# A change to a kernel

A Trainium2 kernel in Tile. Each change is traced through the code before it is run; then its result is given, and at the end why.

## The inputs

The reference program's inputs, by name, type and shape:

~~~text
L0_attn_x: float32 [4, 2048, 256]
L0_attn_w_qkv: float32 [768, 256]
L0_attn_w_out: float32 [256, 256]
L0_ffn_w_router: float32 [8, 256]
L0_ffn_w_gate: float32 [512, 256]
L0_ffn_w_down: float32 [8, 256, 512]
L0_c: float32 [4, 256]
L0_wmod: float32 [256, 1536]
~~~

## The kernel

This version passes the check below. Parts that the changes do not touch are left out, as marked.

~~~python
import math
from contextlib import ExitStack
import concourse.bass as bass
import concourse.tile as tile
from concourse import mybir
from concourse.masks import make_identity, make_upper_triangular
from concourse._compat import with_exitstack
F32 = mybir.dt.float32
AF = mybir.ActivationFunctionType
ALU = mybir.AluOpType
AX = mybir.AxisListType
P = 128
NB, L, D = 4, 2048, 256
DH = 16
NE = 8
HID = 512
N = NB * L
# ... lines 18 to 23 stand in the diff
NF = HID // P
LN_EPS = 1e-5
DEN_EPS = 1e-6
# ... lines 27 to 32 stand in the diff
TPE = CAP // P
BLOCKS = [(0, TPE % 4)] * (TPE % 4 > 0) + [(i, 4) for i in range(TPE % 4, TPE, 4)]
@with_exitstack
def adaln_block(ctx: ExitStack, tc, x, wqkvT, woutT, wrT, wgT, wdT, cT, wmod, out):
# ... lines 37 to 47 stand in the diff
    def load_x(g):
        xs[g] = xpool.tile([P, NT, D], F32, tag="x", name=f"x_{g}")
# ... lines 50 to 55 stand in the diff
    ones_g = const.tile([P, G], F32, name="ones_g")
    hsel = const.tile([P, HPH], F32, name="hsel")
    par = const.tile([P, 2], F32, name="par")
    tri8 = const.tile([P, NE, NE], F32, name="tri8")
    hpick = const.tile([P, NH, 32], F32, name="hpick")
    spread = const.tile([P, NH * HPH, DH], F32, name="spread")
    mhalf = const.tile([P, 2 * NT], F32, name="mhalf")
    vpads = [const.tile([P, NT, D // 32, 3, DH], F32, name=f"vpad{i}") for i in range(2)]
    slots = tc.dram_tile([SLOTS, W], F32, name="slots")
    mod_d = tc.dram_tile([NB, 4, D], F32, name="mod_d")
    free = const.tile([P, W], F32, name="free")
    tok0 = const.tile([P, NT], F32, name="tok0")
    eoff = const.tile([P, NE], F32, name="eoff")
    wqkv_sb = const.tile([P, NH, 3 * D], F32, name="wqkv_sb")
    wout_sb = const.tile([P, NH, D], F32, name="wout_sb")
    wr_sb = const.tile([P, NH, NE], F32, name="wr_sb")
    wg_sb = const.tile([P, NH, HID], F32, name="wg_sb")
    wr32 = const.tile([P, NH, 32], F32, name="wr32")
    modc = const.tile([P, 4, NH, NB], F32, name="modc")
    modr = const.tile([P, NB, 3, D], F32, name="modr")
    ps_sc = tokens.enter_context(tc.tile_pool(name="ps_sc", bufs=1, space=PSUM))
    ps_o = tokens.enter_context(tc.tile_pool(name="ps_o", bufs=1, space=PSUM))
    w1 = tokens.enter_context(tc.tile_pool(name="w1", bufs=1))
    w2 = tokens.enter_context(tc.tile_pool(name="w2", bufs=2))
    w4 = tokens.enter_context(tc.tile_pool(name="w4", bufs=4))
    small = tokens.enter_context(tc.tile_pool(name="small", bufs=2))
    setup = ExitStack()
    sp = setup.enter_context(tc.tile_pool(name="setup", bufs=1))
    hrows = []
    def constants_first():
        nc.gpsimd.memset(mhalf, -0.5)
        make_identity(nc, ident)
        nc.gpsimd.memset(free, 0.0)
        nc.gpsimd.memset(free[:, O_TOK : O_TOK + 1], FAR)
    def constants_heads():
        nc.gpsimd.memset(ones_g, 1.0)
        nc.gpsimd.memset(hsel, 1.0)
        nc.gpsimd.affine_select(
            out=hsel, in_=hsel, compare_op=ALU.is_ge, fill=0.0, base=0,
            pattern=[[-DH, HPH]], channel_multiplier=1,
        )
        nc.gpsimd.affine_select(
            out=hsel, in_=hsel, compare_op=ALU.is_ge, fill=0.0, base=DH - 1,
            pattern=[[DH, HPH]], channel_multiplier=-1,
        )
        for q in range(2):
            nc.vector.tensor_reduce(par[:, q : q + 1], hsel[:, q::2], AX.X, ALU.add)
        nc.gpsimd.memset(hpick, 0.0)
        for h in range(NH):
            nc.gpsimd.tensor_copy(hpick[:, h, h * HPH : (h + 1) * HPH], hsel)
    def constants_spread():
        nc.vector.tensor_reduce(mod32, ident.rearrange("p (j e) -> p e j", e=32), AX.X, ALU.add)
# ... lines 108 to 113 stand in the diff
        nc.gpsimd.tensor_copy(wr32[:, :, :NE], wr_sb)
        nc.gpsimd.memset(tri8, 1.0)
        nc.gpsimd.affine_select(
            out=tri8, in_=tri8, compare_op=ALU.is_gt, fill=0.0, base=0,
            pattern=[[1, NE], [-1, NE]], channel_multiplier=0,
        )
        nc.gpsimd.iota(
            tok0, pattern=[[P, NT]], base=0, channel_multiplier=1, allow_small_or_imprecise_dtypes=True
        )
        nc.gpsimd.iota(
            eoff, pattern=[[CAP, NE]], base=-1, channel_multiplier=0, allow_small_or_imprecise_dtypes=True
        )
    c_sb = sp.tile([P, NH, NB], F32, name="c_sb")
    wmod_sb = sp.tile([P, NH, 6 * D], F32, name="wmod_sb")
    sc = sp.tile([P, NH, NB], F32, name="sc")
# ... lines 129 to 140 left out
    def silu_c():
        th = sp.tile([P, NH, NB], F32, name="th_c")
        nc.scalar.activation(th, c_sb, AF.Tanh, scale=0.5)
        nc.vector.scalar_tensor_tensor(sc, th, 1.0, c_sb, ALU.add, ALU.mult)
        nc.vector.tensor_scalar(sc, sc, 0.5, None, ALU.mult)
    def modulation_columns(which, at):
        pc = bank(f"pc_{at}")
        for i, m in enumerate(which):
            for h in range(NH):
                o = (i * NH + h) * NB
                for k in range(NH):
                    nc.tensor.matmul(
                        pc[:, o : o + NB],
                        wmod_sb[:, k, m * D + h * P : m * D + (h + 1) * P],
                        sc[:, k, :],
                        start=(k == 0),
                        stop=(k == NH - 1),
                    )
        n = NH * NB
        for i in range(2):
            nc.vector.tensor_scalar(
                modc[:, at + i].rearrange("p h b -> p (h b)"), pc[:, i * n : (i + 1) * n], float(i), None, ALU.add
# ... lines 163 to 169 stand in the diff
                    pg[:NB, n * D : (n + 1) * D], sc[:, k, :], wmod_sb[:, k, m * D : (m + 1) * D],
                    start=(k == 0), stop=(k == NH - 1),
                )
        return pg
    def gate_rows(pg):
        sgn = sp.tile([NB, 2 * D], F32, name="sgn")
        neg = sp.tile([NB, 2 * D], F32, name="neg")
        nc.vector.tensor_scalar(sgn, pg[:NB, :], 0.0, 2.0, ALU.is_ge, ALU.mult)
        nc.vector.tensor_scalar(neg, pg[:NB, :], -1.0, 0.25, ALU.mult, ALU.max)
        nc.vector.tensor_tensor(neg, neg, pg[:NB, :], ALU.max)
        nc.vector.scalar_tensor_tensor(
            mod_rows[:, 0::3, :], sgn.rearrange("b (a d) -> b a d", d=D), -1.0,
            neg.rearrange("b (a d) -> b a d", d=D), ALU.add, ALU.mult,
        )
        for i in (0, 3):
            nc.sync.dma_start(mod_d[:, i, :], mod_rows[:, i, :])
        for b in range(NB):
            nc.sync.dma_start(modr[:, b, 0, :], mod_d[b : b + 1, 0, :].to_broadcast([P, D]))
    def norm_rows(pg):
        nc.vector.tensor_scalar(mod_rows[:, 1, :], pg[:NB, :D], 1.0, None, ALU.add)
        nc.vector.tensor_copy(mod_rows[:, 2, :], pg[:NB, D:])
        nc.sync.dma_start(mod_d[:, 1:3, :], mod_rows[:, 1:3, :])
        for b in range(NB):
            nc.sync.dma_start(modr[:, b, 1:3, :], mod_d[b : b + 1, 1:3, :].to_broadcast([P, 2, D]))
    def token_rows():
        setup.close()
        hpool = tokens.enter_context(tc.tile_pool(name="hpool", bufs=1))
        for i in range(HB):
            hr = hpool.tile([P, NT, W], F32, name=f"hrow{i}")
            nc.gpsimd.memset(hr[:, :, O_TOK:], 0.0)
            hrows.append(hr)
    def after(later, earlier):
        for e in earlier:
            tc.add_manual_dep(
                later.ins, e.ins.name, mybir.DependencyInfo(mybir.DependencyClass.Sync, mybir.DependencyReason.DATA),
                reason="rows in DRAM",
            )
    def apart(inst, group, join=True):
# ... lines 208 to 214 stand in the diff
        for j in range(NT):
            nc.scalar.activation(xn[:, j, :], xs[g][:, j, :], AF.Identity, accum_out=sm[:, j : j + 1])
        nm = G_["nm"] = small.tile([P, 2 * NT], F32, tag="nm", name=f"nm_{g}")
        nc.gpsimd.tensor_scalar(nm[:, NT:], sm, -1.0 / D, None, ALU.mult)
    def second_moments(g):
        nm = G_.setdefault("nm", None)
        if nm is None:
            nm = G_["nm"] = small.tile([P, 2 * NT], F32, tag="nm", name=f"nm2_{g}")
        mv = small.tile([P, NT, 2], F32, tag="mvm", name=f"mvm_{g}")
        for j in range(NT):
            nc.vector.bn_aggr(mv[:, j, :], G_["stm"][:, j, :])
        ve = G_["ve"] = small.tile([P, 2 * NT], F32, tag="ve", name=f"ve_{g}")
        nc.gpsimd.tensor_scalar(ve[:, :NT], mv[:, :, 1], LN_EPS, None, ALU.add)
        nc.gpsimd.tensor_scalar(nm[:, :NT], mv[:, :, 0], -1.0, None, ALU.mult)
    def deviations(m, a):
        nm = G_.pop("nm")
        ve = G_.pop("ve", None)
        lo, hi = 0 if m is not None else NT, 2 * NT if a is not None else NT
        if ve is None:
            ve = small.tile([P, 2 * NT], F32, tag="ve", name=f"vea_{a}")
        if a is not None:
# ... lines 236 to 242 left out
            nc.gpsimd.tensor_scalar(ve[:, NT:], sq, 1.0 / D, LN_EPS, ALU.mult, ALU.add)
        rstd = small.tile([P, 2 * NT], F32, tag="rstd", name=f"rstd_{m}_{a}")
        nc.gpsimd.tensor_tensor(rstd[:, lo:hi], ve[:, lo:hi], mhalf[:, lo:hi], ALU.pow)
        nmr = small.tile([P, 2 * NT], F32, tag="nmr", name=f"nmr_{m}_{a}")
        nc.gpsimd.tensor_tensor(nmr[:, lo:hi], nm[:, lo:hi], rstd[:, lo:hi], ALU.mult)
# ... lines 248 to 253 left out
    def spread_of(part, which="m"):
        g, j0, n = part
        st = G_["stm"]
        mv = small.tile([P, NT, 2], F32, tag="mvm", name=f"mvm_{g}_{j0}")
        for j in range(n):
            nc.vector.bn_aggr(mv[:, j, :], st[:, j0 + j, :])
        ve = small.tile([P, NT], F32, tag="vem", name=f"vem_{g}_{j0}")
        nc.gpsimd.tensor_scalar(ve[:, :n], mv[:, :n, 1], LN_EPS, None, ALU.add)
        rstd = small.tile([P, NT], F32, tag="rstdm", name=f"rstdm_{g}_{j0}")
        nc.gpsimd.tensor_tensor(rstd[:, :n], ve[:, :n], mhalf[:, :n], ALU.pow)
        nm = small.tile([P, NT], F32, tag="nmm", name=f"nmm_{g}_{j0}")
        nc.gpsimd.tensor_scalar(nm[:, :n], mv[:, :n, 0], -1.0, None, ALU.mult)
        nmr = small.tile([P, NT], F32, tag="nmrm", name=f"nmrm_{g}_{j0}")
        nc.gpsimd.tensor_tensor(nmr[:, :n], nm[:, :n], rstd[:, :n], ALU.mult)
        G_["ns", which] = nmr, rstd
    def normalise(part, which, src, dst):
        g, j0, n = part
        nmr, rstd = G_.pop(("ns", which))
        for j in range(n):
            nc.scalar.activation(
                dst[:, j0 + j, :], src[:, j0 + j, :], AF.Identity, bias=nmr[:, j : j + 1], scale=rstd[:, j : j + 1]
            )
    def to_features(part, which, m):
        g, j0, n = part
        b = g // GPB
        xn = G_.pop(("xna", g)) if which == "a" else hrows[g % HB]
        hT = w1.tile([P, NH, G], F32, tag=f"hT{which}", name=f"hT{which}_{g}_{j0}")
        for h in range(NH):
            pt = bank(f"pt{which}_{g}_{h}_{j0}")
            for j in range(n):
                nc.tensor.transpose(pt[:, j * P : (j + 1) * P], xn[:, j0 + j, h * P : (h + 1) * P], ident)
# ... lines 285 to 289 left out
    def project(g, name, h, o, bufs, later=False):
        if h == 0:
            G_[name, g] = w2.tile([P, NH, G], F32, tag=name, name=f"{name}_{g}", bufs=bufs)
        hT, dst = G_["hTa", g], G_[name, g]
        pq = bank(f"p{name}_{g}_{h}")
# ... lines 295 to 298 left out
        ex = w2.tile([P, G], F32, tag="ex", name=f"ex{name}_{g}_{h}")
# ... lines 300 to 304 left out
        return nc.vector.scalar_tensor_tensor(dst[:, h, :], ex, 1.0, dst[:, h, :], ALU.min, ALU.add)
    def finish_keys(g):
        for h in range(NH):
            kT, ex = G_["k", g], G_.pop(("ex", g, h))
            nc.vector.scalar_tensor_tensor(kT[:, h, :], ex, 1.0, kT[:, h, :], ALU.min, ALU.add)
    def values(g, j):
        hT, vp = G_["hTa", g], vpads[g % 2]
        pv = bank(f"pv_{g}_{j}")
# ... lines 313 to 321 left out
        for i in range(2):
            nc.scalar.copy(
                vp[:, j + i, :, 0::2, :],
                pv[:, i * D : (i + 1) * D].rearrange("p (a q e) -> p a q e", q=2, e=DH),
            )
    def keys_by_token(g):
        kT = G_["k", g]
        kk = G_["kk", g] = w2.tile([P, NT, NH, P], F32, tag="kk", name=f"kk_{g}")
        for j in range(0, NT, 2):
            pk = bank(f"pk_{g}_{j}")
            for i in range(2):
                for h in range(NH):
                    nc.tensor.transpose(
                        pk[:, (i * NH + h) * P : (i * NH + h + 1) * P],
                        kT[:, h, (j + i) * P : (j + i + 1) * P],
                        ident,
                    )
            inst = nc.scalar.copy(kk[:, j : j + 2].rearrange("p j h s -> p (j h s)"), pk)
        return inst
    def running_keys(g, hs):
        kT = G_["k", g]
        if 0 in hs:
            G_["zc", g] = w2.tile([P, NH, G], F32, tag="zc", name=f"zc_{g}")
            G_["qs", g] = w2.tile([P, NH, G], F32, tag="qs", name=f"qs_{g}")
        zc = G_["zc", g]
        for h in hs:
            nc.vector.tensor_tensor_scan(
                zc[:, h, :], ones_g, kT[:, h, :],
                0.0 if g % GPB == 0 else G_["zc", g - 1][:, h, G - 1 : G],
                ALU.mult, ALU.add,
            )
# ... lines 353 to 367 stand in the diff
        return inst
# ... lines 369 to 379 stand in the diff
                )
# ... lines 381 to 387 stand in the diff
        if 0 in hs:
            G_["qeo", g] = w2.tile([P, NH, 2, G], F32, tag="qeo", name=f"qeo_{g}")
        qeo = G_["qeo", g]
        for h in hs:
            for q in range(2):
# ... lines 393 to 489 stand in the diff
        g, j0, n = part
        b, hr = g // GPB, hrows[g % HB]
        if j0 == 0:
            if g % GPB < HB:
                for j in range(NT):
                    nc.sync.dma_start(
                        hr[:, j, O_GB : O_GB + D], mod_d[b : b + 1, 3, :].to_broadcast([P, D])
                    )
            nc.gpsimd.tensor_scalar(hr[:, :, O_TOK], tok0, float(g * G), None, ALU.add)
        normalise(part, "m", xs[g], hr[:, :, :D])
    def scale_rows(part):
        g, j0, n = part
        h = hrows[g % HB][:, j0 : j0 + n, :D]
        nc.gpsimd.tensor_tensor(h, h, modr[:, g // GPB, 1, :].unsqueeze(1).to_broadcast([P, n, D]), ALU.mult)
    def shift_rows(part):
        g, j0, n = part
        h = hrows[g % HB][:, j0 : j0 + n, :D]
        nc.vector.tensor_tensor(h, h, modr[:, g // GPB, 2, :].unsqueeze(1).to_broadcast([P, n, D]), ALU.add)
    def rows_back(part):
        g, j0, n = part
        hT, hr = G_["hTm", g], hrows[g % HB]
        for j in range(0, n, 2):
            pb = bank(f"pb_{g}_{j0 + j}")
            for i in range(2):
                for h in range(NH):
                    nc.tensor.transpose(
# ... lines 516 to 525 stand in the diff
                    pl[32 * j : 32 * j + 32, :P], wr32[:, k, :], hT[:, k, j * P : (j + 1) * P],
                    start=(k == 0), stop=(k == NH - 1),
                )
        lgT = small.tile([P, P], F32, tag="lgT", name=f"lgT_{g}_{j0}")
        nc.scalar.copy(lgT[: 32 * n, :], pl[: 32 * n, :P])
        G_["lgT", part] = lgT
# ... lines 532 to 538 stand in the diff
        if ("lt", part) not in G_:
            logits_by_token(part)
        lt = G_.pop(("lt", part))
        lg = lt[:, : 32 * n].rearrange("p (j e) -> p j e", j=n)[:, :, :NE]
        def tile_(name, shape, **kw):
            return small.tile([P, NT] + shape, F32, tag=name, name=f"{name}_{g}_{j0}", **kw)[:, :n]
        def wide(t):
            return t.unsqueeze(2).to_broadcast([P, n, NE])
        mx = tile_("mx", [])
        nc.vector.tensor_reduce(mx, lg, AX.X, ALU.max)
        gt_ = tile_("gates", [NE])
        nc.vector.tensor_tensor(gt_, lg, wide(mx), ALU.subtract)
        nc.scalar.activation(gt_, gt_, AF.Exp)
        sm = tile_("sm", [])
        nc.vector.tensor_reduce(sm, gt_, AX.X, ALU.add)
        nc.vector.reciprocal(sm, sm)
        nc.vector.tensor_tensor(gt_, gt_, wide(sm), ALU.mult)
        shape = [P, n, NE, NE]
        other = gt_.unsqueeze(2).to_broadcast(shape)
        own = gt_.unsqueeze(3).to_broadcast(shape)
        ahead = tile_("ahead", [NE, NE], bufs=1)
        nc.vector.tensor_tensor(ahead, other, own, ALU.is_gt)
        tie = tile_("tie", [NE, NE], bufs=1)
        nc.vector.tensor_tensor(tie, other, own, ALU.is_equal)
        nc.vector.tensor_tensor(tie, tie, tri8.unsqueeze(1).to_broadcast(shape), ALU.mult)
        nc.vector.tensor_tensor(ahead, ahead, tie, ALU.add)
        mask = tile_("mask", [NE])
        rank = tile_("rank", [NE])
        nc.vector.tensor_reduce(rank, ahead, AX.X, ALU.add)
        nc.vector.tensor_scalar(mask, rank, 1.5, None, ALU.is_lt)
        cnt = small.tile([P, NT + 1, NE], F32, tag="cnt", name=f"cnt_{g}_{j0}")
        if "cnt" not in state:
            count.memset(cnt[:, 0, :], 0.0)
        else:
            count.tensor_copy(cnt[:, 0, :], state["cnt"])
        for j in range(n):
# ... lines 575 to 584 stand in the diff
        )
        pos = small.tile([P, NT * NE], F32, tag="pos", name=f"pos_{g}_{j0}")
        nc.scalar.copy(pos[:, : n * NE], pp[:, : n * NE])
        G_["pos", part] = pos
    def dispatch(part):
        g, j0, n = part
        gt_, mask, rank, cnt = G_.pop(("route", part))
        hr, pp = hrows[g % HB], G_.pop(("pos", part))[:, : n * NE]
        def tile_(name, shape):
            return small.tile([P, NT] + shape, F32, tag=name, name=f"{name}_{g}_{j0}")[:, :n]
        def wide(t):
            return t.unsqueeze(2).to_broadcast([P, n, NE])
        flat = gt_.rearrange("p j e -> p (j e)")
        slot = tile_("slot", [NE])
        sflat = slot.rearrange("p j e -> p (j e)")
        nc.vector.tensor_scalar(sflat, pp, float(CAP) + 0.5, FAR, ALU.is_gt, ALU.mult)
        nc.vector.tensor_tensor(sflat, sflat, pp, ALU.add)
        nc.vector.tensor_tensor(slot, slot, eoff.unsqueeze(1).to_broadcast([P, n, NE]), ALU.add)
        keep = tile_("keep", [NE])
        kflat = keep.rearrange("p j e -> p (j e)")
        nc.vector.scalar_tensor_tensor(
            kflat, pp, float(CAP) + 0.5, mask.rearrange("p j e -> p (j e)"), ALU.is_lt, ALU.mult
        )
        nc.vector.tensor_tensor(flat, flat, kflat, ALU.mult)
        s2 = tile_("s2", [])
        nc.vector.tensor_reduce(s2, gt_, AX.X, ALU.add)
        nc.vector.tensor_scalar(s2, s2, GATE_EPS, None, ALU.add)
        nc.vector.reciprocal(s2, s2)
        nc.vector.scalar_tensor_tensor(
            hr[:, j0 : j0 + n, O_CW : O_CW + NE], gt_, 0.5, wide(s2), ALU.mult, ALU.mult
        )
        idx = small.tile([P, 2, NT], I32, tag="idx", name=f"idx_{g}_{j0}")
        sel = tile_("sel", [NE])
        own_slot = small.tile([P, 2, NT], F32, tag="own_slot", name=f"own_slot_{g}_{j0}")
        for c in range(2):
            nc.vector.scalar_tensor_tensor(sel, rank, float(c), slot, ALU.is_equal, ALU.mult)
            nc.vector.tensor_reduce(own_slot[:, c, :n], sel, AX.X, ALU.add)
        nc.vector.tensor_copy(idx[:, :, :n], own_slot[:, :, :n])
        G_["idx", part] = idx
    def free_slots(i, then):
        for e in range(NE):
            at = e * CAP + i * P
            init = nc.sync.dma_start(slots[at : at + P, :], free)
            apart(init, "to_slots", join=False)
            after(init, [then])
    def send(part, lo, hi):
        g, j0, n = part
        idx, hr = G_["idx", part], hrows[g % HB]
        for i in range(lo, hi):
            j, c = divmod(i, 2)
            row = nc.gpsimd.indirect_dma_start(
                out=slots[:, :],
                out_offset=bass.IndirectOffsetOnAxis(ap=idx[:, c, j : j + 1], axis=0),
                in_=hr[:, j0 + j, :],
                in_offset=None,
                bounds_check=SLOTS - 1,
                oob_is_err=False,
            )
            apart(row, "to_slots")
            to_slots.append(row)
# ... lines 645 to 649 left out
    def load_rows(b):
        e, i, n = blocks[b]
        rows[b] = e7.tile([P, 4, W], F32, tag="rows", name=f"rows_{b}")
        at = e * CAP + i * P
        load = nc.sync.dma_start(
            rows[b][:, :n, :], slots[at : at + n * P, :].rearrange("(j p) w -> p j w", p=P)
# ... lines 656 to 661 left out
    def block_features(b, h):
# ... lines 663 to 665 left out
        pt = bank(f"pte_{b}_{h}")
# ... lines 667 to 670 left out
        nc.scalar.copy(hTs[b][:, h, : n * P], pt[:, : n * P])
    def gate(b, f):
# ... lines 673 to 675 left out
        ph = ps_m.tile([P, 512], F32, tag="mbank", name=f"ph_{b}_{f}")
# ... lines 677 to 681 left out
        th = e2.tile([P, G], F32, tag="th", name=f"th_{b}_{f}")
        nc.scalar.activation(th[:, :m], ph[:, :m], AF.Tanh, scale=0.5)
        nc.vector.scalar_tensor_tensor(hids[b][:, f, :m], th[:, :m], 1.0, ph[:, :m], ALU.add, ALU.mult)
    def down(b, j):
        e, i, n = blocks[b]
        pe = ps_e.tile([P, 512], F32, tag="pe", name=f"pe_{b}_{j}")
# ... lines 688 to 692 left out
        y = e7.tile([P, D], F32, tag="y", name=f"y_{b}_{j}")
        nc.vector.scalar_tensor_tensor(
            y, pe[:, :D], rows[b][:, j, O_CW + e : O_CW + e + 1], rows[b][:, j, O_GB : O_GB + D],
            ALU.mult, ALU.mult,
        )
        put = nc.gpsimd.indirect_dma_start(
# ... lines 699 to 704 left out
            compute_op=ALU.add,
# ... lines 706 to 709 left out
    NG = N // G
    ET = mybir.EngineType
    with tc.manual_schedule(engines={ET.PE, ET.Activation, ET.DVE, ET.Pool}):
        def first_norm(g):
            G_["xna", g] = w1.tile([P, NT, D], F32, tag="xna", name=f"xna_{g}")
# ... lines 715 to 724 left out
        for vp in vpads:
            nc.vector.memset(vp, 0.0)
# ... lines 727 to 747 left out
        out_bank("po_first")
        last = None
        for s in range(NG * NT + 1):
            g, j = divmod(s, NT)
            tail = s >= (NG - 1) * NT
            nxt = g + 1 if g + 1 < NG else None
            nrm = g + 2 if g + 2 < NG else None
            far = g + 3 if g + 3 < NG else None
            prv = (g - 1, 0, NT) if g >= 1 and not tail else None
            old = (g - 2, 0, NT) if g >= 2 and not tail else None
            early = g == NG - 2
            def done(last=last):
                if last is not None:
                    project_out(*last)
                    if last[1] == NT - 1:
                        added[0].append(nc.sync.dma_start(og[last[0]], xs[last[0]]))
            if g < NG:
# ... lines 765 to 781 stand in the diff
                t = s - (NG - 1) * NT
                if t == 0:
                    done()
                    spread_of(p14)
                    second_norm(p14)
                    send(p13, 0, 4)
                elif t == 1:
                    done()
                    to_features(p14, "m", 2)
                    send(p13, 4, 8)
                    logits(p14)
                elif t == 2:
                    logits_by_token(p14)
                    rows_back(p14)
# ... lines 796 to 799 left out
                elif t == 3:
                    positions(p14)
                    done()
                    to_features(p15a, "m", 2)
                    dispatch(p14)
                    logits(p15a)
                    send(p14, 0, 4)
                else:
                    logits_by_token(p15a)
                    rows_back(p15a)
                    done()
                    spread_of(p15b)
                    ranks(p15a, nc.vector)
                    second_norm(p15b)
                    send(p14, 4, 8)
                    positions(p15a)
                    to_features(p15b, "m", 2)
                    dispatch(p15a)
                    logits(p15b)
                    logits_by_token(p15b)
                    rows_back(p15b)
                    send(p15a, 0, 4)
                    ranks(p15b, nc.vector)
# ... lines 823 to 830 stand in the diff
                gated_out(0)
                sums(2)
                load_x(3)
            elif s == 2:
                modulation_columns((3, 4), 2)
                token_rows()
            if tail:
                pass
            elif j == 0:
                if nxt is not None:
                    project(nxt, "q", 0, 0, 1)
                done()
                if prv is not None:
                    second_moments(prv[0])
                if nxt is not None:
                    project(nxt, "q", 1, 0, 1)
                if nrm is not None or prv is not None:
# ... lines 848 to 880 stand in the diff
                    logits_by_token(prv)
                    scale_rows(prv)
                    send(old, 0, 4)
                elif prv is not None:
                    second_norm(prv)
                if nrm is not None:
                    to_features((nrm, 0, NT), "a", 0)
                done()
                if nxt is not None:
# ... lines 890 to 897 stand in the diff
                if nxt is not None:
                    heads_apart(nxt, (0,))
                if nrm is not None:
                    project(nrm, "k", 0, D, 2, later=True)
                if nxt is not None:
                    heads_apart(nxt, (1,))
                if prv is not None and not early:
                    logits_by_token(prv)
                    ranks(prv)
                done()
                if early:
                    send(old, 4, 8)
                    positions(prv)
                    dispatch(prv)
                    shift_rows(prv)
                if nrm is not None:
                    project(nrm, "k", 1, D, 2, later=True)
                if nrm is not None:
                    finish_keys(nrm)
                if g % GPB == GPB - 1 and g + 1 < NG:
                    gated_out(g // GPB + 1)
                if far is not None:
                    sums(far)
# ... lines 921 to 927 stand in the diff
    ps_e = ctx.enter_context(tc.tile_pool(name="ps_e", bufs=3, space=PSUM))
    e2 = ctx.enter_context(tc.tile_pool(name="e2", bufs=2))
    e3 = ctx.enter_context(tc.tile_pool(name="e3", bufs=3))
    e7 = ctx.enter_context(tc.tile_pool(name="e7", bufs=7))
    nb, per = len(blocks), len(BLOCKS)
    with tc.manual_schedule(engines={ET.PE, ET.Activation, ET.DVE, ET.Pool}):
        for e in range(2):
            load_weights(e)
        for b in range(2 * per):
            load_rows(b)
        for b in range(2):
            numbers(b)
        for h in range(NH):
            block_features(0, h)
# ... lines 942 to 981 left out
~~~

## The check

Each version is built for the chip and then run in the instruction-level simulator with its race detector on. The run must end, and the outputs must be finite and agree with the reference within bounds. A version can fail by a data race, a semaphore race, a deadlock, NaN or inf, wrong values, a read of memory that it has not written, or a refusal by the build. The simulator fills memory that was never written with NaN and refuses most reads of bytes that still belong to an earlier tile. Tile gives a tile its slot at its first write; tiles of one tag take their slots in the order in which the code first writes them, while other ready work may be reordered; a deadlock over slots is found when the kernel is built.

## Change 1, to the kernel above

~~~diff
--- before.py
+++ after.py
@@ -18,6 +18,7 @@
 CAP = math.ceil(N / NE * 1.25)
 G = 512
 NT = G // P
+C = P // 2
 GPB = L // G
 NH = D // P
 HPH = P // DH
@@ -27,6 +28,7 @@
 GATE_EPS = 1e-6
 I32 = mybir.dt.int32
 SLOTS = NE * CAP
+O_SMALL = NH * C + NH * 32
 O_GB, O_CW, O_TOK, W = D, 2 * D, 2 * D + NE, 2 * D + NE + 4
 FAR = 65536.0
 HB = 3
@@ -37,11 +39,15 @@
     nc = tc.nc
     PSUM = bass.MemoryType.PSUM
     const = ctx.enter_context(tc.tile_pool(name="const", bufs=1))
-    ps = ctx.enter_context(tc.tile_pool(name="ps", bufs=3, space=PSUM))
+    ps = ctx.enter_context(tc.tile_pool(name="ps", bufs=2, space=PSUM))
     tokens = ctx.enter_context(ExitStack())
     xpool = tokens.enter_context(tc.tile_pool(name="xpool", bufs=5))
     def bank(name):
         return ps.tile([P, 512], F32, tag="bank", name=name)
+    G_ = {}
+    def score_banks(name):
+        G_["free"] = ps_sc.tile([P, 4, 512], F32, tag="psc", name=name)
+        return G_["free"]
     xg = x.rearrange("(g j p) d -> g p j d", p=P, j=NT)
     og = out.rearrange("(g j p) d -> g p j d", p=P, j=NT)
     xs = {}
@@ -50,6 +56,7 @@
         nc.sync.dma_start(xs[g], xg[g])
     ident = const.tile([P, P], F32, name="ident")
     tri = const.tile([P, P], F32, name="tri")
+    tri_c = const.tile([P, C], F32, name="tri_c")
     bd = const.tile([P, 2, DH], F32, name="bd")
     mod32 = const.tile([P, 32], F32, name="mod32")
     ones = const.tile([P, P], F32, name="ones")
@@ -108,6 +115,8 @@
         nc.gpsimd.tensor_copy(spread, mod32[:, : NH * HPH].unsqueeze(2).to_broadcast([P, NH * HPH, DH]))
     def constants_last():
         make_upper_triangular(nc, tri, 1.0, diag=True)
+        for c in range(2):
+            nc.gpsimd.tensor_copy(tri_c[c * C : (c + 1) * C, :], tri[c * C : (c + 1) * C, c * C : (c + 1) * C])
         nc.gpsimd.tensor_copy(bd, par.unsqueeze(2).to_broadcast([P, 2, DH]))
         nc.gpsimd.memset(ones, 1.0)
         nc.gpsimd.memset(wr32, 0.0)
@@ -163,7 +172,9 @@
             )
     mod_rows = sp.tile([NB, 4, D], F32, name="mod_rows")
     def row_products(i, pair):
-        pg = bank(f"pg_{i}")
+        if i == 0:
+            out_bank("pg")
+        pg = G_["po"][:, i, :]
         for n, m in enumerate(pair):
             for k in range(NH):
                 nc.tensor.matmul(
@@ -208,7 +219,6 @@
         tc.declare_no_dep(inst.ins, group=group, query=mybir.DependencyQuery.ANY_SYNC, reason="different rows")
         if join:
             tc.add_to_no_dep_group(group, inst.ins)
-    G_ = {}
     def sums(g):
         xn = G_["xna", g] = w1.tile([P, NT, D], F32, tag="xna", name=f"xna_{g}")
         sm = small.tile([P, NT], F32, tag="suma", name=f"suma_{g}")
@@ -353,15 +363,16 @@
             nc.gpsimd.tensor_tensor(G_["qs", g][:, h, :], zc[:, h, :], G_["q", g][:, h, :], ALU.mult)
     def denominators(g):
         zq = G_["qs", g]
-        pd = bank(f"pd_{g}")
+        pr = G_["pr", g] = score_banks(f"pr_{g}")
+        pd = pr[:, 1, 2 * P : 3 * P]
         for h in range(NH):
             for j in range(NT):
                 nc.tensor.matmul(
-                    pd[32 * j : 32 * j + 32, :P], hpick[:, h, :], zq[:, h, j * P : (j + 1) * P],
+                    pd[32 * j : 32 * j + 32, :], hpick[:, h, :], zq[:, h, j * P : (j + 1) * P],
                     start=(h == 0), stop=(h == NH - 1),
                 )
         den = small.tile([P, P], F32, tag="den", name=f"den_{g}")
-        nc.vector.tensor_scalar(den, pd[:, :P], DEN_EPS, None, ALU.max)
+        nc.vector.tensor_scalar(den, pd, DEN_EPS, None, ALU.max)
         rden = small.tile([P, P], F32, tag="rden", name=f"rden_{g}")
         inst = nc.vector.reciprocal(rden, den)
         G_["rden", g] = rden
@@ -369,11 +380,11 @@
     def scaled_q(g):
         rden, qT = G_.pop(("rden", g)), G_.pop(("q", g))
         qs = G_["qs", g]
-        pr = ps_sc.tile([P, 4, NH, 2, P], F32, tag="psc", name=f"pr_{g}")
+        pr = G_.pop(("pr", g))
         for h in range(NH):
             for j in range(NT):
                 nc.tensor.matmul(
-                    pr[:, j, h, 0, :],
+                    pr[:, j, h * P : (h + 1) * P],
                     spread[32 * j : 32 * j + 32, h * HPH : (h + 1) * HPH, :].rearrange("p a e -> p (a e)"),
                     rden[32 * j : 32 * j + 32, :],
                     start=True, stop=True,
@@ -381,7 +392,7 @@
         for h in range(NH):
             nc.vector.tensor_tensor(
                 qs[:, h, :].rearrange("p (j t) -> p j t", t=P), qT[:, h, :].rearrange("p (j t) -> p j t", t=P),
-                pr[:, :, h, 0, :], ALU.mult,
+                pr[:, :, h * P : (h + 1) * P], ALU.mult,
             )
     def heads_apart(g, hs=tuple(range(NH))):
         qs = G_["qs", g]
@@ -393,97 +404,104 @@
                 nc.scalar.activation(qeo[:, h, q, :], qs[:, h, :], AF.Copy, scale=par[:, q : q + 1])
     def scores(g, j):
         kT, qeo = G_["k", g], G_["qeo", g]
-        cols = slice(j * P, (j + 1) * P)
-        psc = ps_sc.tile([P, 4, NH, 2, P], F32, tag="psc", name=f"psc_{g}_{j}")
+        psc = score_banks(f"psc_{g}_{j}")
+        hq = psc[:, :, : NH * 2 * C].rearrange("p a (h q t) -> p a h q t", h=NH, q=2)
+        for h in range(NH):
+            for c in range(2):
+                cols = slice(j * P + c * C, j * P + (c + 1) * C)
+                for a in range(4):
+                    r = 32 * a
+                    nc.tensor.matmul(
+                        hq[c * C : (c + 1) * C, a, h], kT[r : r + 32, h, cols], qeo[r : r + 32, h, :, cols],
+                        start=True, stop=True,
+                    )
+        at = w4.tile([P, 4, NH * 2, C], F32, tag="at", name=f"at_{g}_{j}")
+        masked = nc.vector.tensor_tensor(
+            at,
+            psc[:, :, : NH * 2 * C].rearrange("p a (n t) -> p a n t", t=C),
+            tri_c.unsqueeze(1).unsqueeze(1).to_broadcast([P, 4, NH * 2, C]),
+            ALU.mult,
+        )
+        G_["at", g, j] = at.rearrange("p a (h q) t -> p a h q t", h=NH)
+        return masked
+    def keep_state(g, j, cs):
+        po, vp = G_["po"], vpads[g % 2]
         for h in range(NH):
             for a in range(4):
-                r = 32 * a
-                nc.tensor.matmul(
-                    psc[:, a, h], kT[r : r + 32, h, cols], qeo[r : r + 32, h, :, cols],
-                    start=True, stop=True,
-                )
-        for m in range(2):
-            at = w4.tile([P, 2 * NH * 2, P], F32, tag="at", name=f"at_{g}_{j}_{m}")
-            masked = nc.vector.tensor_tensor(
-                at,
-                psc[:, 2 * m : 2 * m + 2].rearrange("p i h q t -> p (i h q) t"),
-                tri.unsqueeze(1).to_broadcast([P, 2 * NH * 2, P]),
-                ALU.mult,
-            )
-            G_["at", g, j, m] = at.rearrange("p (i h q) t -> p i h q t", i=2, h=NH)
-        return masked
-    def keep_state(g, j):
-        both, vp = G_["po"], vpads[g % 2]
-        for h in range(NH):
-            for a in range(4):
-                nc.tensor.matmul(
-                    both[32 * a : 32 * a + 32, D + 32 * h : D + 32 * h + 32],
-                    G_["kk", g][:, j, h, 32 * a : 32 * a + 32], vp[:, j, h * 4 + a, 0::2, :],
-                    start=True, stop=True,
-                )
-    def take_out(last, g, j):
-        lo = 0 if last is not None else D
-        hi = D + 32 * NH if g is not None else D
-        both = w2.tile([P, D + 32 * NH], F32, tag="both", name=f"both_{g}_{j}")
-        nc.scalar.copy(both[:, lo:hi], G_["po"][:, lo:hi])
+                for c in cs:
+                    rows_ = slice(c * C, (c + 1) * C)
+                    o = NH * C + h * 32
+                    nc.tensor.matmul(
+                        po[32 * a : 32 * a + 32, c, o : o + 32],
+                        G_["kk", g][rows_, j, h, 32 * a : 32 * a + 32], vp[rows_, j, h * 4 + a, 0::2, :],
+                        start=True, stop=True,
+                    )
+    def take_out(last, g, j, cs):
+        n, o, k = NH * 32, NH * C, len(cs)
+        po = G_["po"]
         if last is not None:
-            G_[("oT",) + last] = both[:, :D].rearrange("p (h t) -> p h t", h=NH)
-        if g is None:
+            oT = G_[("oT",) + last] = w2.tile([P, NH, 2, C], F32, tag="oT", name=f"oT_{g}_{j}")
+            nc.scalar.copy(
+                oT.rearrange("p h c t -> p c h t"), po[:, :, :o].rearrange("p c (h t) -> p c h t", t=C)
+            )
+        if not cs:
             return
-        add = both[:, D:]
-        if g % GPB == 0 and j == 0:
-            G_["s_acc"] = add
-        elif g % GPB == 0 and j == 1:
-            s_acc = w1.tile([P, NH * 32], F32, tag="s_acc", name=f"s_acc_{g}")
-            nc.gpsimd.tensor_tensor(s_acc, G_["s_acc"], add, ALU.add)
-            G_["s_acc"] = s_acc
-        else:
-            nc.gpsimd.tensor_tensor(G_["s_acc"], G_["s_acc"], add, ALU.add)
-        s_msk = w2.tile([P, NH, 2, DH], F32, tag="s_msk", name=f"s_msk_{g}_{j}")
-        nc.gpsimd.tensor_tensor(
-            s_msk, G_["s_acc"].rearrange("p (h q e) -> p h q e", h=NH, q=2),
-            bd.unsqueeze(1).to_broadcast([P, NH, 2, DH]), ALU.mult,
-        )
-        G_["s_new"] = s_msk
+        first = g % GPB == 0 and j == 0
+        st = w2.tile([P, 2, n], F32, tag="st", name=f"st_{g}_{j}", bufs=3)
+        new = st if first else w2.tile([P, 2, n], F32, tag="new", name=f"new_{g}_{j}")
+        nc.vector.tensor_tensor(
+            new[:, :k].rearrange("p c (h q e) -> p c h q e", h=NH, q=2),
+            po[:, :k, o : o + n].rearrange("p c (h q e) -> p c h q e", h=NH, q=2),
+            bd.unsqueeze(1).unsqueeze(1).to_broadcast([P, k, NH, 2, DH]), ALU.mult,
+        )
+        if not first:
+            nc.gpsimd.tensor_tensor(st[:, 0], G_["state"], new[:, 0], ALU.add)
+        if k == 2:
+            nc.gpsimd.tensor_tensor(st[:, 1], st[:, 0], new[:, 1], ALU.add)
+        G_["mid"] = st[:, 0]
+        G_["next"] = st[:, 1]
     def out_bank(name):
-        G_["po"] = ps_o.tile([P, 512], F32, tag="po", name=name)
+        G_["po"] = ps_o.tile([P, 2, 512], F32, tag="po", name=name)
     def from_state(g, j):
         out_bank(f"po_{g}_{j}")
         po = G_["po"]
-        if g % GPB == 0 and j == 0:
-            return
-        for h in range(NH):
-            for a in range(4):
-                r = slice(32 * a, 32 * a + 32)
-                nc.tensor.matmul(
-                    po[r, h * P : (h + 1) * P], G_["s_old"][r, h].rearrange("p q e -> p (q e)"),
-                    G_["qs", g][r, h, j * P : (j + 1) * P],
-                    start=(h == 0), stop=False,
-                )
+        cs = (1,) if g % GPB == 0 and j == 0 else (0, 1)
+        for h in range(NH):
+            for c in cs:
+                st = G_["state"] if c == 0 else G_["mid"]
+                for a in range(4):
+                    r = slice(32 * a, 32 * a + 32)
+                    nc.tensor.matmul(
+                        po[r, c, h * C : (h + 1) * C], st[r, h * 32 : (h + 1) * 32],
+                        G_["qs", g][r, h, j * P + c * C : j * P + (c + 1) * C],
+                        start=(h == 0), stop=False,
+                    )
+        G_["state"] = G_["next"]
     def attend(g, j):
         po, vp = G_["po"], vpads[g % 2]
-        att = [G_.pop(("at", g, j, m)) for m in range(2)]
+        att = G_.pop(("at", g, j))
         first = g % GPB == 0 and j == 0
         for h in range(NH):
             for q in range(2):
                 for a in range(4):
-                    nc.tensor.matmul(
-                        po[32 * a : 32 * a + 32, h * P : (h + 1) * P],
-                        vp[:, j, h * 4 + a, q : q + 2, :],
-                        att[a // 2][:, a % 2, h, q, :],
-                        start=(first and q == 0),
-                        stop=(q == 1 and (first or h == NH - 1)),
-                    )
+                    for c in range(2):
+                        rows_ = slice(c * C, (c + 1) * C)
+                        nc.tensor.matmul(
+                            po[32 * a : 32 * a + 32, c, h * C : (h + 1) * C],
+                            vp[rows_, j, h * 4 + a, q : q + 2, :],
+                            att[rows_, a, h, q, :],
+                            start=(first and c == 0 and h == 0 and q == 0), stop=(h == NH - 1 and q == 1),
+                        )
     def gated_out(b):
         wob = G_["wob", b] = w2.tile([P, NH, D], F32, tag="wob", name=f"wob_{b}")
         for h in range(NH):
             nc.gpsimd.tensor_tensor(wob[:, h, :], wout_sb[:, h, :], modr[:, b, 0, :], ALU.mult)
     def project_out(g, j):
         wob, oT, xt = G_["wob", g // GPB], G_.pop(("oT", g, j)), xs[g]
-        pw = bank(f"pw_{g}_{j}")
-        for h in range(NH):
-            nc.tensor.matmul(pw[:, :D], oT[:, h, :], wob[:, h, :], start=(h == 0), stop=(h == NH - 1))
-        nc.vector.tensor_tensor(xt[:, j, :], xt[:, j, :], pw[:, :D], ALU.add)
+        pw = G_["free"][:, 0, 2 * P :]
+        for h in range(NH):
+            nc.tensor.matmul(pw, oT[:, h].rearrange("p c t -> p (c t)"), wob[:, h, :], start=(h == 0), stop=(h == NH - 1))
+        nc.vector.tensor_tensor(xt[:, j, :], xt[:, j, :], pw, ALU.add)
         stats(g, j, xt)
     to_slots, added = [], [[] for _ in range(NE + 1)]
     def second_norm(part):
@@ -516,10 +534,10 @@
                         pb[:, i * D + h * P : i * D + (h + 1) * P], hT[:, h, (j + i) * P : (j + i + 1) * P], ident
                     )
             nc.scalar.copy(hr[:, j0 + j : j0 + j + 2, :D], pb.rearrange("p (i d) -> p i d", d=D))
-    def logits(part):
+    def logits(part, beside=False):
         g, j0, n = part
         hT = G_["hTm", g]
-        pl = bank(f"pl_{g}_{j0}")
+        pl = G_["po"][:, 0, O_SMALL : O_SMALL + P] if beside else bank(f"pl_{g}_{j0}")
         for k in range(NH):
             for j in range(n):
                 nc.tensor.matmul(
@@ -532,7 +550,7 @@
     state = {}
     def logits_by_token(part):
         g, j0, n = part
-        lt = G_["lt", part] = bank(f"lt_{g}_{j0}")
+        lt = G_["lt", part] = G_["free"][:, 1, 2 * P : 3 * P]
         nc.tensor.transpose(lt[:, : 32 * n], G_.pop(("lgT", part))[: 32 * n, :], ident[: 32 * n, : 32 * n])
     def ranks(part, count=nc.gpsimd):
         g, j0, n = part
@@ -575,10 +593,10 @@
             count.tensor_tensor(cnt[:, j + 1, :], cnt[:, j, :], mask[:, j, :], ALU.add)
         state["cnt"] = cnt[:, n, :]
         G_["route", part] = gt_, mask, rank, cnt
-    def positions(part):
+    def positions(part, beside=False):
         g, j0, n = part
         gt_, mask, rank, cnt = G_["route", part]
-        pp = bank(f"pp_{g}_{j0}")
+        pp = G_["po"][:, 0, O_SMALL : O_SMALL + P] if beside else bank(f"pp_{g}_{j0}")
         nc.tensor.matmul(pp[:, : n * NE], tri, mask.rearrange("p j e -> p (j e)"), start=True, stop=False)
         nc.tensor.matmul(
             pp[:, : n * NE], ones, cnt[:, :n, :].rearrange("p j e -> p (j e)"), start=False, stop=True
@@ -765,17 +783,17 @@
                 masked = scores(g, j)
                 if 4 + s < TPE:
                     free_slots(4 + s, masked)
-            if prv is not None and j == (2 if early else 3):
-                logits(prv)
             if prv is not None and j == 3 and not early:
                 scale_rows(prv)
             if last is not None:
                 attend(*last)
-            grow = g < NG and not (g % GPB == GPB - 1 and j == NT - 1)
-            if grow:
-                keep_state(g, j)
-            if last is not None or grow:
-                take_out(last, g if grow else None, j)
+            cs = () if g == NG else (0,) if g % GPB == GPB - 1 and j == NT - 1 else (0, 1)
+            keep_state(g, j, cs)
+            if prv is not None and j == (2 if early else 3):
+                logits(prv, beside=True)
+            if old is not None and j == 1:
+                positions(old, beside=True)
+            take_out(last, g, j, cs)
             if tail:
                 p13, p14 = (NG - 3, 0, NT), (NG - 2, 0, NT)
                 p15a, p15b = (NG - 1, 0, 2), (NG - 1, 2, 2)
@@ -823,8 +841,8 @@
                     positions(p15b)
                     dispatch(p15b)
                     send(p15b, 0, 4)
-            if old is not None and j == 3 and not early:
-                send(old, 0, 3)
+            if old is not None and j in (2, 3) and not early:
+                send(old, 3 * (j - 2), 3 * (j - 1))
             if s == 0:
                 free_slots(2, project(1, "k", 0, D, 2))
                 free_slots(3, project(1, "k", 1, D, 2))
@@ -848,33 +866,30 @@
                     deviations(g - 1 if prv is not None else None, nrm)
                 if nxt is not None:
                     running_keys(nxt, (0,))
+                if old is not None:
+                    shift_rows(old)
             elif j == 1:
                 if nxt is not None:
                     keys_by_token(nxt)
                 if early:
                     second_norm(prv)
                 done()
-                if old is not None:
-                    positions(old)
                 if nxt is not None:
                     running_keys(nxt, (1,))
                 if g >= 3:
-                    send((g - 3, 0, NT), 3, 6)
+                    send((g - 3, 0, NT), 6, 8)
                 if nxt is not None:
                     values(nxt, 0)
                     values(nxt, 2)
                 if nrm is not None:
                     normalise((nrm, 0, NT), "a", xs[nrm], G_["xna", nrm])
-                if old is not None:
-                    shift_rows(old)
                 if early:
                     to_features(prv, "m", 2)
+                if old is not None:
                     dispatch(old)
                 if g + 4 < NG:
                     load_x(g + 4)
             elif j == 2:
-                if g >= 3:
-                    send((g - 3, 0, NT), 6, 8)
                 if nxt is not None:
                     denominators(nxt)
                 if early:
@@ -890,8 +905,6 @@
                     scaled_q(nxt)
                 if early:
                     ranks(prv)
-                elif old is not None:
-                    dispatch(old)
                 if prv is not None and not early:
                     to_features(prv, "m", 2)
             else:
@@ -921,7 +934,6 @@
             last = None
             if g < NG:
                 from_state(g, j)
-                G_["s_old"] = G_.get("s_new")
                 last = (g, j)
     tokens.close()
     ps_m = ctx.enter_context(tc.tile_pool(name="ps_m", bufs=2, space=PSUM))
~~~

### Trace

1. Hunks in order.
- Constants: C = 64; O_SMALL = 2·64 + 2·32 = 192.
- Pools: `ps` 3→2 banks; `score_banks` makes a [P,4,512] tile, tag "psc", kept as `G_["free"]`.
- `tri_c`: a new constant [P,64], filled by two Pool copies.
- `row_products`: its bank moves from tag "bank" to `G_["po"][:, i, :]`.
- `denominators`/`scaled_q`: share one psc tile, pd in bank 1 columns 256:384.
- `scores`, `keep_state`, `take_out`, `from_state`, `attend`: split into two 64-token halves; po grows to two banks; tags oT, st, new replace both, s_acc, s_msk.
- `project_out`: pw in free bank 0, columns 256:512. `logits_by_token`: free bank 1, columns 256:384.
- `logits`, `positions`: optional `beside`, in po bank 0, columns 192:320.
- Loop: `positions(old)`, `shift_rows`, `dispatch(old)` and the sends move earlier; `s_old` goes.

2. PSUM space. ps 2 + psc 4 (4·512 fp32 = 8 KiB) + po 2 = 8 banks, exactly all. After `tokens.close()`: ps 2 + ps_m 2 + ps_e 3 = 7. SBUF: removed 2560 + 512 + 256 bytes, added oT 2048, st 1536, new 1024, tri_c 256, about 1.5 KiB more. Small; no sum is formed.

3. `tri_c`. Rows 64c..64c+63 take `tri[64c:.., 64c:..]`, so tri_c[64c+s, t] is 1 for s ≤ t. Both loops together write all 128 rows, after `make_upper_triangular`. `scores` reads all of it.

4. `scores`. For h, c, a: lhsT `kT[r:r+32, h, cols]` has K=32, M=64; rhs `qeo[r:r+32, h, :, cols]` has N=2·64=128; output `hq[c*C:(c+1)*C, a, h]`, partitions 0 or 64, bank a, columns 128h. Do two row tiles meet in a bank? The Trainium skill's PSUM page forbids different row tiles in one bank at once; row tile a writes only bank a. Coverage: both partition halves, both h, all a, so the mask's read of columns 0:256 finds everything written. The mask has three free dims and one PSUM input.

5. `attend` and `from_state` flags, ordinary step. `from_state` h=0 has `start=True` per bank c and quadrant a; h=1 finds clear bits and overwrites columns 64:128. `attend` then accumulates with no start. First step of a batch: `cs = (1,)`, so bank 1 is started by `from_state` with `G_["mid"]`. Bank 0 is started by `start=(first and c == 0 and h == 0 and q == 0)` for each a. Does h=1 in bank 0 accumulate stale data? The h=0 start cleared the whole bank × quadrant, and only columns 0:64 were set since; h=1, q=0 overwrites, q=1 adds. Right.

6. Row tiles in po. `attend` and `keep_state` use rows 64c and write bank c only, so the two 64-row tiles never share a bank. `from_state` row tile a writes quadrant a, as the old code's did. Between `from_state` and `attend` lies `scores` and a wait on the DVE mask, so they do not overlap.

7. Does a later start damage a sum? `keep_state` (columns 128:192) comes after `attend` has finished, and each of its matmuls is a group by itself. `logits(beside)` starts and adds per quadrant at 192:320; `positions(beside)` runs at j==1, logits at j==2 or 3. Clearing touches bits, not data, so oT columns and state columns survive until `take_out`.

8. State recurrence by hand. s=0: `new = st`, st[:,0] is chunk 0, st[:,1] = st0 + chunk 1; mid = st[:,0], next = st[:,1]. `from_state(0,0)` uses mid for c=1, then `G_["state"] = G_["next"]`. s=1: st[:,0] = state + new0, st[:,1] = st0 + new1; c=0 reads state, c=1 mid. Last of a batch (s=15): cs=(0,), k=1, st[:,1] is unwritten and becomes state; is it read? s=16 is first: `if not first` skips the add and `from_state` skips c=0. Then state is replaced. Not read. s=64: cs=(), loops empty, `take_out` returns after oT.

9. Slots. st_s is read up to `from_state(s+1)` and `take_out(s+1)`; bufs=3 suffices. oT lives within its step. `at` is popped one step later, bufs=4.

10. Operand of the state mask: `tensor_tensor` over [P, k, NH, 2, DH], four free dims. The Trainium skill speaks of three 3-D patterns for this form. As memory, new merges to one run, po to (c, 64), bd to the zero-step dims of k and NH and a run of 32, so three dims hold it all. Whether the builder folds them is not printed; this stays a residual doubt of refusal.

11. `G_["free"]` lifetime. Every `done()` comes after that step's `scores`. At j==2, `denominators` replaces free with pr; earlier psc accesses (the mask) are already issued, and `done()` then uses pr. Does pw collide with `scaled_q`? pw is bank 0, 256:512; `scaled_q` writes 0:256 of bank j from row tile j. Disjoint, and bank dependencies within the tile order PE against DVE. pd and the early lt share bank 1, 256:384: den is read before `logits_by_token` is issued, so that write waits.

12. Is lt read after free has been replaced? At j==3, `ranks(prv)` follows at once. Early: lt at j==2, `ranks(prv)` later in the same j==2, before the next `scores`. Tail t=2: ranks(p14) lies in lines left out, but `positions(p14)` at t=3 needs its route; the printed lines show no use after `scores` at s=63 beyond that. t=4: no new scores; p15b's lt overwrites p15a's after `ranks(p15a, ...)`.

13. `row_products`. `out_bank("pg")` at i=0, both banks used, then `out_bank("po_first")` after the left-out calls. Call order of the two is not printed; i=0 must come first, as the names suggest.

14. Two bank slots only. Users shown allocate, write, copy out at once; the long holders (lt, pg) have left the tag, and so have beside pl, pp, pw and pd. So no cycle forms.

15. Moved routing. `ranks(prv)` for part g at group g+1 j==3; `positions(old)` at group g+2 j==1, copied by ACT before `dispatch(old)` in the same j==1. `shift_rows(old)` at j==0 follows `scale_rows` of the previous j==3. Sends: 0–3 at j==2, 3–6 at j==3, 6–8 at the next group's j==1, each after dispatch. Early group: old sent 0–4 and 4–8; (NG−5) finishes 6–8 at j==1. Every index once. hrows slot g%3 is rewritten a group after the last send. idx: bufs=2, and the last send of a part precedes the next dispatch but one.

16. Engine pairs on po: ACT copies oT, DVE masks state, both on banks 0 and 1. Tile serialises same-bank pairs of two engines in one tensor, reads included.

17. Weighing. No certain fault was found. The riskiest new access is the shared spare columns of psc; it is closed by the fact that `done()` and `ranks` fall before the next `score_banks` call. The leftover risk is a build refusal over the four-dim mask in `take_out`. The forecast is a pass.

Verdict before the run: it passes the check (chance of passing: 71 in 100).

### Result

The version passed the check. It also gave the right result on a Trainium2 chip.

## Why change 1 passed

A near version was refused by the build:

~~~text
AssertionError: matmul: the stationary operand (lhsT) lowers to [[384, 128], [192, 2], [1, 64]], which must be a [K, M] pattern with exactly one free dimension (got 3 dims including the partition dim); slice or rearrange lhsT so its free dims merge (the compiler back end: "RHS AP can only have one free dimension")
  line 994, in kernel: adaln_block(tc, *aps, o)
  line 879, in adaln_block: done()
  line 782, in done: project_out(*last)
  line 506, in project_out: nc.tensor.matmul(pw, oT[:, h], wob[:, h, :], start=(h == 0), stop=(h == NH - 1))
~~~

From that version to this one:

~~~diff
--- before.py
+++ after.py
@@ -438,14 +438,11 @@
                     )
     def take_out(last, g, j, cs):
-        n, o = NH * 32, NH * C
-        both = w2.tile([P, 2, o + n], F32, tag="both", name=f"both_{g}_{j}")
-        lo, hi = 0 if last is not None else o, o + n if cs else o
-        if last is not None and len(cs) == 1:
-            nc.scalar.copy(both[:, :, :o], G_["po"][:, :, :o])
-            lo = o
-        k = len(cs) if cs else 2
-        nc.scalar.copy(both[:, :k, lo:hi], G_["po"][:, :k, lo:hi])
+        n, o, k = NH * 32, NH * C, len(cs)
+        po = G_["po"]
         if last is not None:
-            G_[("oT",) + last] = both[:, :, :o].rearrange("p c (h t) -> p h c t", h=NH)
+            oT = G_[("oT",) + last] = w2.tile([P, NH, 2, C], F32, tag="oT", name=f"oT_{g}_{j}")
+            nc.scalar.copy(
+                oT.rearrange("p h c t -> p c h t"), po[:, :, :o].rearrange("p c (h t) -> p c h t", t=C)
+            )
         if not cs:
             return
@@ -453,7 +450,7 @@
         st = w2.tile([P, 2, n], F32, tag="st", name=f"st_{g}_{j}", bufs=3)
         new = st if first else w2.tile([P, 2, n], F32, tag="new", name=f"new_{g}_{j}")
-        nc.gpsimd.tensor_tensor(
+        nc.vector.tensor_tensor(
             new[:, :k].rearrange("p c (h q e) -> p c h q e", h=NH, q=2),
-            both[:, :k, o:].rearrange("p c (h q e) -> p c h q e", h=NH, q=2),
+            po[:, :k, o : o + n].rearrange("p c (h q e) -> p c h q e", h=NH, q=2),
             bd.unsqueeze(1).unsqueeze(1).to_broadcast([P, k, NH, 2, DH]), ALU.mult,
         )
@@ -504,5 +501,5 @@
         pw = G_["free"][:, 0, 2 * P :]
         for h in range(NH):
-            nc.tensor.matmul(pw, oT[:, h], wob[:, h, :], start=(h == 0), stop=(h == NH - 1))
+            nc.tensor.matmul(pw, oT[:, h].rearrange("p c t -> p (c t)"), wob[:, h, :], start=(h == 0), stop=(h == NH - 1))
         nc.vector.tensor_tensor(xt[:, j, :], xt[:, j, :], pw, ALU.add)
         stats(g, j, xt)
~~~

The easiest place to break was the stationary operand of `project_out`. The two 64-token halves lie in separate PSUM banks, yet one matmul needs all 128 token columns as a single free dimension of lhsT. The rule comes from the message: lhsT must be "a [K, M] pattern with exactly one free dimension".

In the near version oT was a view of `both`, a `[P, 2, o + n]` tile with o = 128 and n = 64. A partition row is 384 elements, and the halves lie 192 apart with 64 used in each. `oT[:, h]` is therefore `[[384, 128], [192, 2], [1, 64]]`, exactly what the message prints. A step of 192 over runs of 64 cannot merge.

This version gives oT its own tile, `w2.tile([P, NH, 2, C], F32, tag="oT", ...)`. The ACT copy does the reordering through `oT.rearrange("p h c t -> p c h t")`. For one h, the halves are then 64 apart with runs of 64, so `oT[:, h].rearrange("p c t -> p (c t)")` is one run of 128. The tile layout is what makes that rearrange possible. Whether `oT[:, h]` on the new tile would build without it: not run.

The mask now reads po directly on `nc.vector`, which may read PSUM; GpSimd may not.

The trace in hindsight. The forecast was right, but the trace did not test the spot where the near version broke: step 9 follows only oT's lifetime, and no step forms the lhsT of `project_out`. Steps 4, 5, 7 and 8, on coverage, start flags and the state recurrence, carried the pass and recount correctly.

Step 11 is false in "Every done() comes after that step's `scores`": `scores(g, j)` stands under `if g < NG`, so at s = 64 there is none and `done()` uses the tile from s = 63. Step 12 itself says "no new scores" there, and nothing breaks. Step 6 is wrong in its last sentence for the same reason: at s = 64 no `scores` lies between `from_state` and `attend`, and in every step the mask that `attend` waits for stands before `from_state` in the code, not between the two.

Step 10's doubt about the mask's dimensions is settled: the build took it. Steps 12 (where `ranks(p14)` stands) and 13 (order of the `row_products` calls) rested on left-out lines. Step 14 asserted that no slot cycle forms without tracing one; the build found none.

To carry over. When a change splits a tile into halves that a later matmul takes together as lhsT, write out that operand's step and count pairs and check that its free dims merge into one.
